# A change to a kernel

A Trainium2 kernel in raw Bass. Each change is traced through the code before it is run; then its result is given, and at the end why.

## The inputs

The reference program's inputs, by name, type and shape:

~~~text
L0_attn_x: float32 [32, 256, 128]
L0_attn_Wqkv: float32 [128, 384]
L0_attn_bqkv: float32 [384]
L0_attn_W1p: float32 [128, 64]
L0_attn_W2p: float32 [128, 64]
L0_attn_plucker_scale: float32 [16]
L0_attn_Wout: float32 [128, 128]
L0_attn_bout: float32 [128]
L0_ffn_weight_q: int8 [128, 128]
L0_ffn_weight_scale: float32 [128]
L0_ffn_bias: float32 [128]
L1_attn_Wc_down: float32 [128, 64]
L1_attn_Wq_up: float32 [64, 128]
L1_attn_Wkv_up: float32 [64, 16]
L1_attn_Wc_proj: float32 [128, 128]
L1_ffn_wqkv: float32 [2, 128, 1536]
L1_ffn_q_scale: float32 [2, 64]
L1_ffn_k_scale: float32 [2, 64]
L1_ffn_wo: float32 [2, 512, 128]
L1_ffn_ln_g: float32 [2, 128]
L1_ffn_ln_b: float32 [2, 128]
L1_ffn_w1: float32 [2, 128, 682]
L1_ffn_b1: float32 [2, 682]
L1_ffn_w2: float32 [2, 341, 128]
L1_ffn_b2: float32 [2, 128]
~~~

## The kernel

This version passes the check below. Parts that the changes do not touch are left out, as marked.

~~~python
from contextlib import ExitStack
import concourse.bass as bass
from concourse import mybir
P = 128
T = 256
NT = T // P
D = 128
H = 16
DH = D // H
R = 4
G = H // R
W = P // R
QC = 64
NC = T // QC
DEPTH = 4
QDEPTH = 6
LAG = 2
SEGS = 4
LATEST = 8
ONE = DH + 6
HW = DH + 1
NL = 6
HL = H * NL
WH = 8
WD = 64
INNER = WH * WD
WIN = 64
NW = T // WIN
HP = WH // 2
HID = 341
HCH = [(0, 128), (128, 128), (256, HID - 256)]
LN_EPS = 1e-5
Q_EPS = 1e-6
LINE_EPS2 = 1e-24
ROUND = 12582912.0
ALU = mybir.AluOpType
ACT = mybir.ActivationFunctionType
AX = mybir.AxisListType.X
# ... lines 39 to 41 left out
def build(nc, ins, out, NB, phases=("A", "B", "C0", "D0", "C1", "D1"), debug=None):
    ctx = ExitStack()
    with ctx:
        def sb(name, shape, dt=F32):
            return ctx.enter_context(nc.sbuf_tensor(name, shape, dt))
        NCONST = 19
        NSETUP = 7
        SECOND = NB + 1
# ... lines 50 to 56 left out
        def S(name):
            name = goes_on.get(name, (name,))[0]
            if name not in sems:
                sems[name] = ctx.enter_context(nc.semaphore(name))
            return sems[name]
        def at(name, count):
            return count + goes_on.get(name, (name, 0))[1] * NB
        def seen(count):
            return not isinstance(count, int) or count > 0
        def carry(eng):
            eng.sem_inc(S("carried"), 1)
        def scratch(name):
            return nc.dram_tensor(name, (NB * T, D), F32, kind="Internal").ap()
# ... lines 70 to 72 left out
        def tile_of(dram, b):
            return dram[bass.ds(b * T, T), :].rearrange("(t p) d -> p t d", p=P)
        nat = ctx.enter_context(nc.psum_tensor("nat", [P, 4, 512], F32))
        t_ps = ctx.enter_context(nc.psum_tensor("t_ps", [P, 2, 512], F32))
        bank6, bank7 = (ctx.enter_context(nc.psum_tensor(f"bank{k}", [P, 512], F32)) for k in (6, 7))
        bank4, bank5 = t_ps[:, 0], t_ps[:, 1]
        query_ps, key_ps = nat, t_ps
        ident = sb("ident", [P, P])
        ident_bf = sb("ident_bf", [P, P], BF16)
        tri_T = sb("tri_T", [P, W])
        tri = sb("tri", [P, 2, 2, QC], BF16)
        one_row = sb("one_row", [P, 1])
        neg_half = sb("neg_half", [P, 64])
# ... lines 86 to 132 left out
        lrn = sb("lrn", [P, NT * H])
        qT = sb("qT", [P, QDEPTH, G, T])
        kT = sb("kT", [P, QDEPTH, G, T])
        v_blk = sb("v_blk", [P, QDEPTH, NC, R, 2, W])
        negmax = sb("negmax", [P, R, 2, NC])
        negmax_T = sb("negmax_T", [P, W])
        pT = sb("pT", [P, 2, 2 * R * QC * (1 + 2 + 3 + 4)])
        part = sb("part", [P, 2 * T])
        inv = sb("inv", [P, NT * 2 * R, 2])
# ... lines 142 to 171 left out
        on = sb("on", [P, NT, INNER])
# ... lines 173 to 190 left out
        def bc(ap, n):
            return ap.unsqueeze(len(ap.shape)).broadcast_to(list(ap.shape) + [n])
        def pipeline(eng, step):
            def on(i):
                return tuple(0 <= i + s < NB for s in (1, 0, -1, -2))
            for i in range(-1, NB + 2):
                step(i, i % 2, on(i))
        def causal_pipeline(eng, parts):
            for g in range(-1, SECOND + NB + LATEST):
                for seg in range(SEGS):
                    for layer, part in enumerate(parts):
                        i = g - SECOND * layer
                        if i >= -1:
                            part(i, seg, lambda s: 0 <= i - s < NB,
                                 lambda s: -LAG * layer <= i - s < NB - LAG * (1 - layer))
        def key_chunk(jc):
            return T - QC * jc, 2 * R * (T * jc - QC * jc * (jc - 1) // 2)
        def query_unit(u):
            return NC - 1 - u // 2, u % 2
        def key_unit(u):
            return NC - 1 - query_unit(u)[0], 1 - u % 2
        def layer_of(n):
            return n // NB
        QUERY_AHEAD, KEY_AHEAD = 1, 0
        def query_bank(r):
            return query_ps[:, r]
        def key_bank(r):
            return key_ps[:, r % 2]
        def sp_causal(sp, layer):
            base = layer * NB
            def load(i, n, m):
                if layer == 1:
                    sp.wait_ge(S("stored"), 16 * (i + 1))
                    carry(sp)
                if seen(n - 3):
                    sp.wait_ge(S("xn"), n - 3)
                    carry(sp)
                if seen(n):
                    sp.wait_ge(S("xl"), 16 * n)
                    carry(sp)
                sp.dma_start(xt[:, m], tile_of(x_in if layer == 0 else x1_d, i)).then_inc(S("xl"), 16)
            def load_again(i, n, m):
                if seen(n - 3):
                    sp.wait_ge(S("res_a" if layer == 0 else "added"), n - 3)
                    carry(sp)
                if seen(n):
                    sp.wait_ge(S("xr"), 16 * n)
                    carry(sp)
                sp.dma_start(xr[:, m], tile_of(x_in if layer == 0 else x1_d, i)).then_inc(S("xr"), 16)
            def maxima_in(n, m):
                sp.wait_ge(S("ntr"), n + 1)
                carry(sp)
                for j in range(2):
                    for half in range(2):
                        rows = QC * j + W * half
                        to = qT[ONE:P:W, n % QDEPTH, 2 * j:2 * j + 2].rearrange("p k (c h w) -> p (k c) h w", c=NC, h=2)
                        sp.dma_start(to[:, :, half], negmax_T[rows:rows + W]).then_inc(S("neg"), 16)
            def xn_out(i, n, m):
                sp.wait_ge(S("xn"), n + 1)
                carry(sp)
                if seen(i):
                    sp.wait_ge(S("xn_stored"), 16 * i)
                    carry(sp)
                sp.dma_start(tile_of(xn_d, i), xn[:, m]).then_inc(S("xn_stored"), 16)
            def store(i, n, m):
                sp.wait_ge(S("added"), n + 1)
                carry(sp)
                if seen(n):
                    sp.wait_ge(S("stored"), 16 * n)
                    carry(sp)
                sp.dma_start(tile_of(x1_d if layer_of(n) == 0 else x2_d, n % NB), res[:, m]).then_inc(S("stored"), 16)
            def step(i, seg, on, late):
                def at_stage(s):
                    return i - s, base + i - s, (base + i - s) % DEPTH
                if (layer, seg) == (0, 0):
                    if on(4):
                        maxima_in(*at_stage(4)[1:])
                elif (layer, seg) == (0, 1):
                    if on(4):
                        load_again(*at_stage(4))
                elif (layer, seg) == (0, 2):
                    if on(-1):
                        load(*at_stage(-1))
                    if late(6):
                        store(*at_stage(6))
                elif (layer, seg) == (1, 0):
                    if on(5):
                        load_again(*at_stage(5))
                elif (layer, seg) == (1, 1):
                    if on(3):
                        maxima_in(*at_stage(3)[1:])
                elif (layer, seg) == (1, 2):
                    if on(-1):
                        load(*at_stage(-1))
                    if late(5):
                        store(*at_stage(5))
                elif (layer, seg) == (1, 3):
                    if on(0):
                        xn_out(*at_stage(0))
            return step
        x_in = ins["x"]
        def natural(dram, b):
            return dram[bass.ds(b * T, T), :].rearrange("(t p) d -> p t d", p=P)
        def load_shifted(sp, src, i, par, name):
            half = D // 2
            sp.dma_start(hs[:, par, :, 0:half], natural(src, i)[:, :, 0:half]).then_inc(S(name), 16)
            sp.dma_start(hs[1:P, par, 0, half:D], src[bass.ds(i * T, P - 1), half:D]).then_inc(S(name), 16)
            sp.dma_start(hs[:, par, 1, half:D], src[bass.ds(i * T + P - 1, P), half:D]).then_inc(S(name), 16)
# ... lines 299 to 369 left out
        def _(sp):
# ... lines 371 to 386 left out
            for layer in range(2):
                if f"C{layer}" not in phases:
                    continue
                if layer == 1:
# ... lines 391 to 401 left out
                sp.wait_ge(S("c_stored"), 16 * NB * (layer + 1))
                if f"D{layer}" not in phases:
                    continue
                pipeline(sp, sp_ffn(sp, layer))
# ... lines 406 to 413 left out
        def pool_causal(pool, layer):
            base = layer * NB
            tt = nc.gpsimd.tensor_tensor
            def rstd_of(n, m):
                pool.wait_ge(S("vare"), n + 1)
                tt(rstd[:], vare[:], neg_half[:, 0:NT], ALU.pow).then_inc(S("rstd"), 1)
            def line_differences(n, m):
                pool.wait_ge(S("prod"), n + 1)
                if seen(n):
                    pool.wait_ge(S("ql"), n)
                tt(lines[:], prod[:, 0], prod[:, 1], ALU.subtract).then_inc(S("lines"), 1)
            def line_squares(n, m):
                pool.wait_ge(S("lines"), n + 1)
                if seen(n):
                    pool.wait_ge(S("lss_raw"), n)
                tt(lines2[:], lines[:], lines[:], ALU.mult).then_inc(S("lines2"), 1)
            def line_norms(n, m):
                pool.wait_ge(S("lss"), n + 1)
                if seen(n):
                    pool.wait_ge(S("ql"), n)
                tt(lrn[:], lss[:], neg_half[:, 0:NT * H], ALU.pow).then_inc(S("lrn"), 1)
            def key_lines(n, m):
                pool.wait_ge(S("ql"), n + 1)
                tt(lines_of(ka, m), lines_of(qa, m, True), j_coef[:], ALU.mult).then_inc(S("kl"), 1)
            def residual_a(n, m):
                pool.wait_ge(S("xr"), 16 * (n + 1))
                if seen(n - 3):
                    pool.wait_ge(S("stored"), 16 * (n - 3))
                tt(res[:, m], xr[:, m], bias1[:], ALU.add).then_inc(S("res_a"), 1)
            def residual_b(n, m):
                pool.wait_ge(S("ffn"), n + 1)
                pool.wait_ge(S("res_a"), n + 1)
                tt(res[:, m], res[:, m], ffn[:, m], ALU.add).then_inc(S("res_out"), 1)
            def step(i, seg, on, late):
                def do(what, s, *args):
                    if on(s):
                        what(*args, base + i - s, (base + i - s) % DEPTH)
                if (layer, seg) == (0, 0):
                    do(rstd_of, 0)
                    do(residual_b, 5)
                    do(line_norms, 2)
                elif (layer, seg) == (0, 3):
                    do(key_lines, 2)
                    do(residual_a, 4)
                    do(line_differences, 1)
                    do(line_squares, 1)
                elif (layer, seg) == (1, 0):
                    do(rstd_of, 0)
            return step
        def pool_window(pool, layer):
            base = layer * NB
            tt = nc.gpsimd.tensor_tensor
            def step(i, par, on):
                if not on[1]:
                    return
                n = base + i
                def add_halves(t, a):
                    pool.wait_ge(S(f"c_rot{t}{a}"), n + 1)
                    tt(rot[:, t, a], rot[:, t, a], rot2[:, t, a], ALU.add).then_inc(S(f"c_rs{t}{a}"), 1)
# ... lines 473 to 491 left out
        def pool_ffn(pool, layer):
            base = layer * NB
            tt = nc.gpsimd.tensor_tensor
            def step(i, par, on):
                ahead, front, core, last = on
                n, nf = base + i - 1, base + i
                if core:
# ... lines 499 to 503 left out
                    else:
                        if seen(n):
                            pool.wait_ge(S("d_res"), at("d_res", n))
                        tt(hb[:], hx[:, 1 - par], b2[:], ALU.add).then_inc(S("d_hb"), 1)
                        if seen(i if not isinstance(i, int) else i):
                            pool.wait_ge(S("d_hb"), i if not isinstance(i, int) else i)
                        if seen(16 * i):
                            pool.wait_ge(S("d_x2"), 16 * i)
# ... lines 512 to 515 left out
                        pool.wait_ge(S("d_hn"), at("d_hn", nf + 1))
                    tt(drstd[:], dvare[:], neg_half[:, 0:NT], ALU.pow).then_inc(S("d_rstd"), 1)
            return step
        def lines_of(tile, m, turned=False):
            ap = tile[:, m].rearrange("p t h w -> p (t h) w")
            if not turned:
                return ap[:, :, DH:DH + NL]
            last = ap[:, :, DH + NL - 1:DH + NL]
            return bass.AP(last.tensor, last.offset, [list(last.ap[0]), [W, NT * H], [-1, NL]])
        @block.gpsimd
        def _(pool):
            nc.gpsimd.memset(neg_half[:], -0.5).then_inc(S("setup"), 1)
            nc.gpsimd.memset(v_blk[:], 0.0).then_inc(S("setup"), 1)
            nc.gpsimd.memset(qa[:], 0.0).then_inc(S("setup"), 1)
            nc.gpsimd.memset(ka[:], 0.0).then_inc(S("setup"), 1)
            pool.wait_ge(S("setup"), 4)
            for j in range(2):
                sums = v_blk[QC * j:QC * j + QC].rearrange("p m c r k w -> p (m c r k) w")
                nc.gpsimd.memset(sums[:, :, HW * j + DH:HW * j + DH + 1], 1.0).then_inc(S("setup"), 1)
                pool.wait_ge(S("setup"), 5 + j)
            nc.gpsimd.memset(ka[:].rearrange("p m t h w -> p (m t h) w")[:, :, ONE:ONE + 1], 1.0).then_inc(S("setup"), 1)
            pool.wait_ge(S("setup"), NSETUP)
            pool.wait_ge(S("consts_done"), 1)
            causal_pipeline(pool, [pool_causal(pool, layer) for layer in range(2)])
            for layer in range(2):
                if f"C{layer}" in phases:
                    if layer == 0:
                        pool.wait_ge(S("room"), 1)
                        nc.gpsimd.memset(wv[:], 1.0).then_inc(S("w_zeros"), 1)
                        nc.gpsimd.memset(hs[:], 0.0).then_inc(S("w_zeros"), 1)
                    pipeline(pool, pool_window(pool, layer))
                if f"D{layer}" in phases:
                    pipeline(pool, pool_ffn(pool, layer))
        mm = nc.tensor.matmul
        def pe_causal(pe, layer):
            base = layer * NB
            tr = nc.tensor.transpose
            def mask(tile, columns, which, r, j):
                rows = slice(QC * (r // 2), QC * (r // 2) + QC)
                mm(tile[QC * j:QC * j + QC, columns[0]:columns[1]].rearrange("p (k s) -> p k s", k=2)[:, :, columns[2]:columns[2] + QC],
                   ident_bf[rows, rows], tri[rows, which], start=True, stop=False, skip_group_check=True,
                   tile_position=(QC * (r // 2), QC * j))
            def query_scores(u, n, r, j, k):
                c, g, keys = query_unit(u)[0], 2 * j + k, QC * (query_unit(u)[0] + 1)
                return mm(query_bank(r)[QC * j:QC * j + QC, keys * k:keys * k + keys], qT[W * r:W * r + W, n % QDEPTH, g, QC * c:QC * c + QC],
                          kT[W * r:W * r + W, n % QDEPTH, g if layer == 0 else 0, 0:keys], start=False, stop=True,
                          skip_group_check=True, tile_position=(W * r, QC * j))
            def key_scores(u, n, r, j, k):
                jc, g, qs = key_unit(u)[0], 2 * j + k, key_chunk(key_unit(u)[0])[0]
                return mm(key_bank(r)[QC * j:QC * j + QC, qs * k:qs * k + qs],
                          kT[W * r:W * r + W, n % QDEPTH, g if layer_of(n) == 0 else 0, QC * jc:QC * jc + QC],
                          qT[W * r:W * r + W, n % QDEPTH, g, QC * jc:T], start=False, stop=True,
                          skip_group_check=True, tile_position=(W * r, QC * j))
            def scores(u, n, has_queries, has_keys):
                old = n - LAG
                if has_queries:
                    if u == 0:
                        pe.wait_ge(S("q_out"), 2 * n + 2)
                        pe.wait_ge(S("k_out"), 2 * n + 2)
                    if seen(8 * n + u - QUERY_AHEAD):
                        pe.wait_ge(S("max"), 8 * n + u - QUERY_AHEAD)
                if has_keys:
                    if u == 0:
                        pe.wait_ge(S("neg"), 64 * (old + 1))
                    if seen(8 * old + u - KEY_AHEAD):
                        pe.wait_ge(S("e"), 8 * old + u - KEY_AHEAD)
                (c, rp), (jc, kp) = query_unit(u), key_unit(u)
                keys, qs = QC * (c + 1), key_chunk(jc)[0]
                carry(pe)
                for r in range(2):
                    for j in range(2):
                        if has_queries:
                            mask(query_bank(2 * rp + r), (0, 2 * keys, QC * c), 0, 2 * rp + r, j)
                        if has_keys:
                            mask(key_bank(2 * kp + r), (0, 2 * qs, 0), 1, 2 * kp + r, j)
                for k in range(2):
                    for r in range(2):
                        for j in range(2):
                            if has_queries:
                                last_q = query_scores(u, n, 2 * rp + r, j, k)
                            if has_keys:
                                last_k = key_scores(u, old, 2 * kp + r, j, k)
                if has_queries:
                    last_q.then_inc(S("nat"), 1)
                if has_keys:
                    last_k.then_inc(S("t"), 1)
            def values(c, n, m):
                pe.wait_ge(S("e"), 8 * n + 2 * c + 2)
                if c == 0:
                    pe.wait_ge(S("v_out"), n + 1)
                    if seen(n):
                        pe.wait_ge(S("added"), n)
                jc = key_unit(2 * c)[0]
                qs, p0 = key_chunk(jc)
                for k in range(2):
                    for r in range(R):
                        at0 = p0 + qs * (2 * r + k)
                        last = mm(bank6[W * r:W * r + W, T * k + QC * jc:T * k + T], v_blk[:, n % QDEPTH, jc, r, k],
                                  pT[:, n % 2, at0:at0 + qs], start=(c == 0 and k == 0), stop=(c == NC - 1),
                                  skip_group_check=True, tile_position=(0, W * r))
                if c == NC - 1:
                    last.then_inc(S("pv"), 1)
            def part_T(n, m):
                pe.wait_ge(S("part"), n + 1)
                for t in range(NT):
                    for k in range(2):
                        last = tr(bank6[:, P * (2 * t + k):P * (2 * t + k) + P], part[:, T * k + P * t:T * k + P * t + P], ident[:])
                last.then_inc(S("part_T"), 1)
            def heads_out_T(n, m):
                pe.wait_ge(S("heads_out"), n + 1)
                for t in range(NT):
                    last = tr(bank6[:, P * t:P * t + P], heads_out[:, t], ident[:])
                last.then_inc(S("oT_ps"), 1)
            def project(n, m):
                pe.wait_ge(S("oT"), n + 1)
                for t in range(NT):
                    last = mm(bank6[:, D * t:D * t + D], oT[:, P * t:P * t + P],
                              (w_out if layer_of(n) == 0 else w_proj)[:], start=True, stop=True)
                last.then_inc(S("y"), 1)
            def tokens_T(n, m):
                if layer == 0:
                    pe.wait_ge(S("xq"), n + 1)
                    if seen(n - 1):
                        pe.wait_ge(S("k_out"), 2 * (n - 1))
                else:
                    pe.wait_ge(S("xn"), n + 1)
                    pe.wait_ge(S("k_out"), 2 * NB)
                    pe.wait_ge(S("q_out"), 2 * n)
                for t in range(NT):
                    last = tr(bank7[:, P * t:P * t + P], xn[:, m, t], ident[:])
# ... lines 646 to 650 left out
            def heads(n, m):
                pe.wait_ge(S("xT"), n + 1)
                for t in range(NT):
                    last = mm(bank7[:, T * t:T * t + T], xnT[:, m, P * t:P * t + P], w_qk[:], start=True, stop=True)
                last.then_inc(S("qk_ps"), 1)
            def line_points(n, m):
                pe.wait_ge(S("qk_out"), n + 1)
                for t in range(NT):
                    last = mm(bank7[:, P * t:P * t + P], xnT[:, m, P * t:P * t + P], w_p[:].rearrange("p a h c -> p (a h c)"),
                              start=True, stop=True)
                last.then_inc(S("L_ps"), 1)
            def values_of(n, m):
                pe.wait_ge(S("pl"), n + 1)
                for jc in range(NC):
                    for j in range(2):
                        mm(bank7[QC * j:QC * j + QC, QC * jc:QC * jc + QC], xnT[:, m, QC * jc:QC * jc + QC],
                           w_v[:].rearrange("p (r c) -> p r c", r=R)[:, :, 2 * DH * j:2 * DH * j + 2 * DH],
                           start=True, stop=True, skip_group_check=True, tile_position=(0, QC * j))
                for t in range(NT):
                    last = mm(bank7[:, T + D * t:T + D * t + D], xqT[:, m, P * t:P * t + P], w_int[:],
                              start=True, stop=True, skip_group_check=True)
                last.then_inc(S("v_ps"), 1)
            def heads_T(tile, jg, n, m, out):
                for g in (2 * jg, 2 * jg + 1):
                    for t in range(NT):
                        c0 = T * (g % 2) + P * t
                        last = tr(bank7[:, c0:c0 + P], tile[:, m, t, R * g:R * g + R], ident[:])
                last.then_inc(S(out), 1)
            def queries_T(jg, n, m):
                if jg == 0:
                    pe.wait_ge(S("ql"), n + 1)
                    pe.wait_ge(S("ffn"), min(n + 2, NB))
                else:
                    pe.wait_ge(S("q_out"), 2 * n + 1)
                heads_T(qa, jg, n, m, "q_ps")
            def keys_T(jg, n, m):
                if jg == 0:
                    pe.wait_ge(S("kl"), n + 1)
                    pe.wait_ge(S("q_out"), 2 * n + 2)
                else:
                    pe.wait_ge(S("k_out"), 2 * n + 1)
                heads_T(ka, jg, n, m, "k_ps")
            def latent(n, m):
                pe.wait_ge(S("xT"), n + 1)
                mm(bank7[0:64, 0:T], wc_down[:], xnT[:, m], start=True, stop=True).then_inc(S("lat_ps"), 1)
            def latent_kv_K(n, m):
                pe.wait_ge(S("lat_out"), n - base + 1)
                mm(bank7[:, 0:T], wk_up[:], latT[:, m], start=True, stop=True, skip_group_check=True)
            def latent_kv_V(n, m):
                for jc in range(NC):
                    for j in range(2):
                        last = mm(bank7[QC * j:QC * j + QC, T + QC * jc:T + QC * jc + QC], latT[:, m, QC * jc:QC * jc + QC],
                                  wv_up[:].unsqueeze(1).broadcast_to([64, 2 * R, DH]),
                                  start=True, stop=True, skip_group_check=True, tile_position=(0, QC * j))
                last.then_inc(S("v_ps"), 1)
            def latent_q(jg, n, m):
                if jg == 0:
                    pe.wait_ge(S("v_out"), n + 1)
                    pe.wait_ge(S("k_out"), 2 * n + 2)
                else:
                    pe.wait_ge(S("q_out"), 2 * n + 1)
                for g in (2 * jg, 2 * jg + 1):
                    last = mm(bank7[:, T * (g % 2):T * (g % 2) + T], wq_up[:, g], latT[:, m], start=True, stop=True,
                              skip_group_check=True)
                last.then_inc(S("q_ps"), 1)
            def step(i, seg, on, late):
                def do(what, s, *args):
                    if what is scores:
                        if on(s) or late(s + LAG):
                            scores(*args, base + i - s, on(s), late(s + LAG))
                    elif on(s):
                        what(*args, base + i - s, (base + i - s) % DEPTH)
                def do_late(what, s, *args):
                    if late(s):
                        what(*args, base + i - s, (base + i - s) % DEPTH)
                if (layer, seg) == (0, 0):
# ... lines 727 to 732 left out
                    do(scores, 3, 0)
                elif (layer, seg) == (0, 1):
                    do_late(part_T, 6)
                    do(tokens_T, 1)
                    do(scores, 3, 1)
                    do_late(heads_out_T, 6)
                    do(heads, 1)
                elif (layer, seg) == (0, 2):
                    do(scores, 3, 2)
                    do_late(project, 6)
# ... lines 743 to 745 left out
                    do_late(values, 5, 0)
                elif (layer, seg) == (0, 3):
                    do(scores, 3, 4)
                    do(queries_T, 2, 0)
                    do(scores, 3, 5)
                    do(queries_T, 2, 1)
                    do_late(values, 5, 1)
                elif (layer, seg) == (1, 0):
                    do_late(values, 5, 2)
                    do_late(values, 5, 3)
# ... lines 756 to 758 left out
                    do(scores, 2, 1)
                elif (layer, seg) == (1, 1):
                    do_late(heads_out_T, 5)
                    do(latent, 1)
                    do(scores, 2, 2)
                    do_late(project, 5)
                    do(latent_kv_K, 1)
                elif (layer, seg) == (1, 2):
                    do(scores, 2, 3)
                    do(latent_kv_V, 1)
                    do_late(values, 4, 0)
                    do(scores, 2, 4)
                    do(latent_q, 1, 0)
                elif (layer, seg) == (1, 3):
                    do(scores, 2, 5)
                    do_late(values, 4, 1)
# ... lines 775 to 777 left out
            return step
        slot_bank = [[nat[:, 2 * k + j] for j in range(2)] for k in range(2)]
        gate_bank = [slot_bank[0][0], slot_bank[0][1], slot_bank[1][0]]
        unit_ps = [nat[:, 2 * t:2 * t + 2] for t in range(NT)]
        front_bank = (bank4, bank5, bank6, bank7)
        def head_out(t):
            return unit_ps[t][:, :, 0:HP * (WD + 1)].rearrange("p r (h d) -> p r h d", h=HP)
        def pe_window(pe, layer):
            base = layer * NB
            tr = nc.tensor.transpose
            def score(t, n, par):
# ... lines 789 to 796 left out
                for r in range(2):
                    for j in range(2):
                        rows = slice(WD * r, WD * r + WD)
                        mm(ps[WIN * j:WIN * j + WIN, r], ident_bf[rows, rows], wmask_bf[rows, min(2 * t + j, 1)],
                           start=True, stop=False, skip_group_check=True, tile_position=(WD * r, WIN * j))
                for hp in range(HP):
                    for r in range(2):
                        for j in range(2):
                            w, rows = 2 * t + j, slice(WD * r, WD * r + WD)
                            k0, k1 = WIN * max(w - 1, 0), WIN * w + WIN
                            last = mm(ps[WIN * j:WIN * j + WIN, r, hp, 0:k1 - k0], wqT[rows, par, hp, WIN * w:WIN * w + WIN],
                                      wkT[rows, par, hp, k0:k1], start=False, stop=True, skip_group_check=True,
                                      tile_position=(WD * r, WIN * j))
                last.then_inc(S(f"c_score{t}"), 1)
            def probs_T(t, n):
                pe.wait_ge(S(f"c_exp{t}"), at(f"c_exp{t}", n + 1))
                for r in range(2):
                    for hp in range(HP):
                        last = tr(unit_ps[t][:, r, P * hp:P * hp + P], wprobs[:, t, r, hp], ident[:])
                last.then_inc(S(f"c_pT_ps{t}"), 1)
            def values(t, n, par):
                pe.wait_ge(S(f"c_pT{t}"), at(f"c_pT{t}", n + 1))
                if t == 0:
                    pe.wait_ge(S("c_v0"), n + 1)
                else:
                    pe.wait_ge(S("c_v1"), at("c_v1", n + 1))
                    pe.wait_ge(S("c_vm"), 32 * (n + 1))
                for r in range(2):
                    for hp in range(HP):
                        for j in range(2):
                            tokens = ((0, 0), (2, 1))[t][j]
                            last = mm(head_out(t)[WIN * j:WIN * j + WIN, r, hp], wpT[:, t, r, hp, WIN * j:WIN * j + WIN],
                                      wv[:, par, tokens, 2 * hp + r], start=True, stop=True, skip_group_check=True,
                                      tile_position=(0, WIN * j))
                last.then_inc(S(f"c_pv{t}"), 1)
            def out_T(t, n):
                pe.wait_ge(S(f"c_on{t}"), at(f"c_on{t}", n + 1))
                for hp in range(HP):
                    last = tr(unit_ps[t][:, 0, P * hp:P * hp + P], on[:, t, P * hp:P * hp + P], ident[:])
                last.then_inc(S(f"c_oT_ps{t}"), 1)
            def project(t, n):
                pe.wait_ge(S(f"c_oT{t}"), at(f"c_oT{t}", n + 1))
                for hp in range(HP):
                    last = mm(unit_ps[t][:, 1, 0:D], woT[:, t, hp], wo[:, hp],
                              start=(hp == 0), stop=(hp == HP - 1), skip_group_check=True)
                last.then_inc(S(f"c_y{t}"), 1)
            def qk(nf, t, a, par):
                k = 2 * (1 - a) + t
                if a == 1 and t == 1:
                    pe.wait_ge(S("c_hT"), nf + 1)
                free = f"c_qT{k}" if k < 2 else f"c_kT{k - 2}"
                if seen(nf):
                    pe.wait_ge(S(free), nf)
                mm(front_bank[k][:], hT[:, par, P * t:P * t + P], w3[:, INNER * a:INNER * a + INNER],
                   start=True, stop=True).then_inc(S(f"c_qk{t}{a}"), 1)
            def val(nf, t, par):
                pe.wait_ge(S(f"c_rot{t}1"), nf + 1)
                mm(front_bank[t][:], hT[:, par, P * t:P * t + P], w3[:, 2 * INNER:3 * INNER],
                   start=True, stop=True).then_inc(S(f"c_v{t}_ps"), 1)
            def heads_T(nf, a):
                for j in range(2):
# ... lines 858 to 872 left out
            def hidden_T(nf, par):
                pe.wait_ge(S("c_hs"), 48 * (nf + 1))
                if seen(nf):
                    pe.wait_ge(S("c_kT1"), nf)
                for t in range(NT):
                    last = tr(front_bank[3][:, P * t:P * t + P], hs[:, par, t], ident[:])
                last.then_inc(S("c_xT"), 1)
# ... lines 880 to 918 left out
        def pe_ffn(pe, layer):
            base = layer * NB
            def step(i, par, on):
                ahead, front, core, last = on
                n, nf, no, cp = base + i - 1, base + i, base + i - 2, 1 - par
                if core:
# ... lines 925 to 927 left out
                    for c, (c0, m) in enumerate(HCH):
                        mm(gate_bank[c][0:m, 0:T], w1[:, HID + c0:HID + c0 + m],
                           hnT[:, cp], start=True, stop=True, skip_group_check=True).then_inc(S(f"d_g{c}"), 1)
                if front:
                    pe.wait_ge(S("d_hn"), at("d_hn", nf + 1))
# ... lines 933 to 955 left out
        def _(pe):
            pe.wait_ge(S("consts_done"), 1)
            mm(bank6[:, 0:D], b_vrow[:], w_out[:], start=True, stop=True).then_inc(S("bv_ps"), 1)
            pe.wait_ge(S("setup_dve"), 1)
            causal_pipeline(pe, [pe_causal(pe, layer) for layer in range(2)])
# ... lines 961 to 971 left out
        def act_causal(act, layer):
            base = layer * NB
            copy = nc.scalar.copy
            def exponentials(u, n, m):
                act.wait_ge(S("t"), 8 * n + u + 1)
                if seen(n - 1):
                    act.wait_ge(S("pv"), n - 1)
                jc, kp = key_unit(u)
                qs, p0 = key_chunk(jc)
                p0 += 4 * qs * kp
                nc.scalar.activation(pT[:, n % 2, p0:p0 + 4 * qs].rearrange("p (r s) -> p r s", r=2),
                                     key_ps[:, :, 0:2 * qs], ACT.Exp).then_inc(S("e"), 1)
            def part_out(n, m):
                act.wait_ge(S("pv"), n + 1)
                if seen(n):
                    act.wait_ge(S("part_T"), n)
                copy(part[:], bank6[:]).then_inc(S("part"), 1)
            def transposed_out(n, m):
                act.wait_ge(S("oT_ps"), n + 1)
                if seen(n):
                    act.wait_ge(S("y"), n)
                copy(oT[:], bank6[:, 0:T]).then_inc(S("oT"), 1)
# ... lines 994 to 1006 left out
            def points_out(n, m):
                act.wait_ge(S("L_ps"), n + 1)
                if seen(n - 1):
                    act.wait_ge(S("prod"), n - 1)
                copy(pl[:, n % 2].rearrange("p a (t h) c -> p t a (h c)", t=NT),
                     bank7[:, 0:T].rearrange("p (t a c) -> p t a c", t=NT, a=2)).then_inc(S("pl"), 1)
            def values_out(n, m):
                act.wait_ge(S("v_ps"), n + 1)
                if seen(n - QDEPTH + 1):
                    act.wait_ge(S("pv"), n - QDEPTH + 1)
                for j in range(2):
                    rows = slice(QC * j, QC * j + QC)
                    first = v_blk[rows, n % QDEPTH, 0, 0, 0, HW * j:HW * j + 1]
                    to = bass.AP(first.tensor, first.offset, [list(first.ap[0]), [2 * W, NC * R], [W, 2], [1, DH]])
                    c0 = 0 if layer == 0 else T
                    last = copy(to, bank7[rows, c0:c0 + T].rearrange("p (a k d) -> p a k d", k=2, d=DH))
                last.then_inc(S("v_out"), 1)
            def queries_out(jg, n, m):
                act.wait_ge(S("q_ps"), 2 * n + jg + 1)
                if seen(n - QDEPTH + 1):
                    act.wait_ge(S("t"), 8 * (n - QDEPTH + 1))
                copy(qT[:, n % QDEPTH, 2 * jg:2 * jg + 2].rearrange("p g t -> p (g t)"), bank7[:]).then_inc(S("q_out"), 1)
            def keys_out(jg, n, m):
                act.wait_ge(S("k_ps"), 2 * n + jg + 1)
                if seen(n - QDEPTH + 1):
                    act.wait_ge(S("t"), 8 * (n - QDEPTH + 1))
                copy(kT[:, n % QDEPTH, 2 * jg:2 * jg + 2].rearrange("p g t -> p (g t)"), bank7[:]).then_inc(S("k_out"), 1)
            def key_out(n, m):
                act.wait_ge(S("v_ps"), n + 1)
                if seen(n - QDEPTH + 1):
                    act.wait_ge(S("t"), 8 * (n - QDEPTH + 1))
                nc.scalar.activation(kT[:, n % QDEPTH, 0], bank7[:, 0:T], ACT.Identity, bias=one_row[:]).then_inc(S("k_out"), 2)
            def step(i, seg, on, late):
                def do(what, s, *args):
                    if on(s):
                        what(*args, base + i - s, (base + i - s) % DEPTH)
                def do_late(what, s, *args):
                    if late(s):
                        what(*args, base + i - s, (base + i - s) % DEPTH)
# ... lines 1046 to 1089 left out
            def softmax(t, n, par):
                act.wait_ge(S(f"c_bias{t}"), at(f"c_bias{t}", n + 1))
                for r in range(2):
                    for hp in range(HP):
                        h = 2 * hp + r
                        last = nc.scalar.activation(wprobs[:, t, r, hp], unit_ps[t][:, r, P * hp:P * hp + P], ACT.Exp,
                                                    bias=wbias[:, t, r, hp:hp + 1], scale=q_rn[:, par, t, h:h + 1])
                last.then_inc(S(f"c_exp{t}"), 1)
            def probs_out(t, n):
                act.wait_ge(S(f"c_pT_ps{t}"), at(f"c_pT_ps{t}", n + 1))
                copy(wpT[:, t].rearrange("p r h q -> p (r h q)"),
                     unit_ps[t].rearrange("p r k -> p (r k)")).then_inc(S(f"c_pT{t}"), 1)
            def out_T(t, n):
                act.wait_ge(S(f"c_oT_ps{t}"), at(f"c_oT_ps{t}", n + 1))
                copy(woT[:, t].rearrange("p h q -> p (h q)"), unit_ps[t][:, 0]).then_inc(S(f"c_oT{t}"), 1)
            def square(nf, t, a):
                act.wait_ge(S(f"c_qk{t}{a}"), nf + 1)
                if seen(nf):
                    act.wait_ge(S("c_ss_raw"), at("c_ss_raw", 2 * nf - a))
                nc.scalar.activation(sq[:, a, t], front_bank[2 * (1 - a) + t][:], ACT.Square).then_inc(S(f"c_sq{t}{a}"), 1)
            def val_out(nf, t, par):
                act.wait_ge(S(f"c_v{t}_ps"), at(f"c_v{t}_ps", nf + 1))
                if seen(nf - 1):
                    act.wait_ge(S("c_pv1"), at("c_pv1", nf - 1))
                    act.wait_ge(S("c_vm"), 32 * (nf - 1))
                copy(wv[:, par, t, :, 0:WD], front_bank[t][:].rearrange("p (h d) -> p h d", h=WH)).then_inc(S(f"c_v{t}"), 1)
            def heads_out(nf, a, par):
                for j in range(2):
                    act.wait_ge(S(f"c_T{a}{j}"), nf + 1)
                    if seen(nf - 1):
                        act.wait_ge(S("c_score1"), at("c_score1", nf - 1))
                    copy((wkT if a else wqT)[:, par, 2 * j:2 * j + 2].rearrange("p h t -> p (h t)"),
                         front_bank[2 * a + j][:]).then_inc(S(f"c_kT{j}" if a else f"c_qT{j}"), 1)
# ... lines 1123 to 1178 left out
        def _(act):
            causal_pipeline(act, [act_causal(act, layer) for layer in range(2)])
            for layer in range(2):
                if f"C{layer}" in phases:
                    pipeline(act, act_window(act, layer))
                if f"D{layer}" in phases:
                    act.wait_ge(S("w_ready"), layer + 1)
                    pipeline(act, act_ffn(act, layer))
        def dve_causal(dve, layer):
            base = layer * NB
            v = nc.vector
            def negmax_of(u, n, m):
                dve.wait_ge(S("nat"), 8 * n + u + 1)
                if u == 0 and seen(n):
                    dve.wait_ge(S("ntr"), n)
                c, rp = query_unit(u)
                keys = QC * (c + 1)
                v.tensor_reduce(negmax[:, 2 * rp:2 * rp + 2, :, c],
                                query_ps[:, 2 * rp:2 * rp + 2, 0:2 * keys].rearrange("p r (k s) -> p r k s", k=2), axis=AX,
                                op=ALU.max, negate=True).then_inc(S("max"), 1)
            def negmax_rows(n, m):
                dve.wait_ge(S("max"), 8 * n + 8)
                if seen(n):
                    dve.wait_ge(S("neg"), 64 * n)
                v.transpose(negmax_T[:], negmax[:].rearrange("p r k c -> p (r k c)")).then_inc(S("ntr"), 1)
            def divide_a(n, m):
                dve.wait_ge(S("part_T"), n + 1)
                both = bank6[:].rearrange("p (a w) -> p a w", w=W)[:, :, 0:2 * HW].rearrange("p a (j d) -> p a j d", d=HW)
                v.reciprocal(inv[:], both[:, :, :, DH]).then_inc(S("inv"), 1)
            def divide_b(n, m):
                dve.wait_ge(S("inv"), n + 1)
                both = bank6[:].rearrange("p (a w) -> p a w", w=W)[:, :, 0:2 * HW].rearrange("p a (j d) -> p a j d", d=HW)
                for t in range(NT):
                    some = slice(2 * R * t, 2 * R * t + 2 * R)
                    last = v.tensor_tensor(heads_out[:, t].rearrange("p (j a d) -> p a j d", j=2, d=DH), both[:, some, :, 0:DH],
                                           bc(inv[:, some], DH), ALU.mult)
                last.then_inc(S("heads_out"), 1)
            def add_out(n, m):
                dve.wait_ge(S("y"), n + 1)
                if layer_of(n) == 0:
                    dve.wait_ge(S("res_out"), n + 1)
                else:
                    dve.wait_ge(S("xr"), 16 * (n + 1))
                    if seen(n - 3):
                        dve.wait_ge(S("stored"), 16 * (n - 3))
                v.tensor_tensor(res[:, m].rearrange("p t d -> p (t d)"), bank6[:, 0:T],
                                (res if layer_of(n) == 0 else xr)[:, m].rearrange("p t d -> p (t d)"),
                                ALU.add).then_inc(S("added"), 1)
            def norm_a(n, m):
                dve.wait_ge(S("xl"), 16 * (n + 1))
                for t in range(NT):
                    last = v.bn_stats(stats[:, t], xt[:, m, t])
                last.then_inc(S("stats"), 1)
                dve.wait_ge(S("stats"), n + 1)
                carry(dve)
                for t in range(NT):
                    last = v.bn_aggr(mv[:, t], stats[:, t])
                last.then_inc(S("mv"), 1)
                dve.wait_ge(S("mv"), n + 1)
                v.tensor_scalar(vare[:], mv[:, :, 1], LN_EPS, None, ALU.add).then_inc(S("vare"), 1)
            def norm_b(n, m):
                dve.wait_ge(S("rstd"), n + 1)
                if seen(n - 3):
                    dve.wait_ge(S("X_ps"), n - 3)
                if layer == 1:
                    if seen(n - base - 3):
                        dve.wait_ge(S("xn_stored"), 16 * (n - base - 3))
                for t in range(NT):
                    last = v.tensor_scalar(xn[:, m, t], xt[:, m, t], mv[:, t, 0:1], rstd[:, t:t + 1],
                                           ALU.subtract, ALU.mult)
                last.then_inc(S("xn"), 1)
            def norm_c(n, m):
                dve.wait_ge(S("xn"), n + 1)
                v.tensor_reduce(amax[:], xn[:, m], axis=AX, op=ALU.max, apply_absolute_value=True).then_inc(S("amax"), 1)
                dve.wait_ge(S("amax"), n + 1)
                v.tensor_scalar(xscale[:, m], amax[:], Q_EPS, 1.0 / 127.0, ALU.max, ALU.mult).then_inc(S("xscale"), 1)
                dve.wait_ge(S("xscale"), n + 1)
                v.reciprocal(xinv[:], xscale[:, m]).then_inc(S("xinv"), 1)
# ... lines 1257 to 1262 left out
            def heads_in(n, m):
                dve.wait_ge(S("qk_ps"), n + 1)
                if seen(n - 3):
                    dve.wait_ge(S("k_ps"), 2 * (n - 3))
                ps = bank7[:].rearrange("p (t a h d) -> p a t h d", t=NT, a=2, h=H)
                b = b_qk[:].rearrange("p t (a h d) -> p a t h d", a=2, h=H)
                v.tensor_tensor(qa[:, m, :, :, 0:DH], ps[:, 0], b[:, 0], ALU.add)
                v.tensor_tensor(ka[:, m, :, :, 0:DH], ps[:, 1], b[:, 1], ALU.add).then_inc(S("qk_out"), 1)
            def line_products(n, m):
                dve.wait_ge(S("pl"), n + 1)
                if seen(n):
                    dve.wait_ge(S("lines"), n)
                for a, b0, count, c0 in ((0, 1, 3, 0), (1, 2, 2, 3), (2, 3, 1, 5)):
                    other = pl[:, n % 2, 1, :, b0:b0 + 1]
                    turned = bass.AP(other.tensor, other.offset, [list(other.ap[0]), [-4 * NT * H, 2], [4, NT * H], [1, count]])
                    last = v.tensor_tensor(prod[:, :, :, c0:c0 + count],
                                           pl[:, n % 2, :, :, a:a + 1].broadcast_to([P, 2, NT * H, count]), turned, ALU.mult)
                last.then_inc(S("prod"), 1)
            def line_sums(n, m):
                dve.wait_ge(S("lines2"), n + 1)
                if seen(n):
                    dve.wait_ge(S("lrn"), n)
                v.tensor_reduce(lss[:], lines2[:], axis=AX, op=ALU.add).then_inc(S("lss_raw"), 1)
                dve.wait_ge(S("lss_raw"), n + 1)
                v.tensor_scalar(lss[:], lss[:], LINE_EPS2, None, ALU.max).then_inc(S("lss"), 1)
            def query_lines(n, m):
                dve.wait_ge(S("lrn"), n + 1)
                v.tensor_tensor(lines_of(qa, m), lines[:], bc(lrn[:], NL), ALU.mult).then_inc(S("ql"), 1)
            def ffn_out(n, m):
                dve.wait_ge(S("v_out"), n + 1)
                if seen(n - 3):
                    dve.wait_ge(S("res_out"), n - 3)
                for t in range(NT):
                    last = v.scalar_tensor_tensor(ffn[:, m, t], bank7[:, T + D * t:T + D * t + D], xscale[:, m, t:t + 1],
                                                  ws_b[:], ALU.mult, ALU.mult)
                last.then_inc(S("ffn"), 1)
            def latent_out(n, m):
                dve.wait_ge(S("lat_ps"), n - base + 1)
                if seen(n - 3):
                    dve.wait_ge(S("q_ps"), 2 * (n - 3))
                v.tensor_copy(latT[:, m], bank7[0:64, 0:T]).then_inc(S("lat_out"), 1)
            def step(i, seg, on, late):
                def do(what, s, *args):
                    if on(s):
                        what(*args, base + i - s, (base + i - s) % DEPTH)
                def do_late(what, s, *args):
                    if late(s):
                        what(*args, base + i - s, (base + i - s) % DEPTH)
# ... lines 1311 to 1354 left out
        def dve_window(dve, layer):
# ... lines 1356 to 1375 left out
            def square_sums(nf, a):
# ... lines 1377 to 1386 left out
                dve.wait_ge(S("c_ss_raw"), at("c_ss_raw", count + 1))
                v.tensor_scalar(wss[:, a], wss[:, a], LINE_EPS2, None, ALU.max).then_inc(S("c_ss"), 1)
            def negmax_of(t, n, par):
                dve.wait_ge(S(f"c_score{t}"), at(f"c_score{t}", n + 1))
                v.tensor_reduce(wnegmax[:, t].rearrange("p r h -> p (r h)"),
                                unit_ps[t].rearrange("p r (h k) -> p (r h) k", h=HP), axis=AX, op=ALU.max,
                                negate=True).then_inc(S(f"c_max{t}"), 1)
                dve.wait_ge(S(f"c_max{t}"), at(f"c_max{t}", n + 1))
                dve.wait_ge(S("c_rn"), at("c_rn", n + 1))
                v.tensor_tensor(wbias[:, t], wnegmax[:, t], q_rn[:, par, t].rearrange("p (h r) -> p r h", r=2),
                                ALU.mult).then_inc(S(f"c_bias{t}"), 1)
            def divide(t, n):
                dve.wait_ge(S(f"c_pv{t}"), at(f"c_pv{t}", n + 1))
                v.reciprocal(winv[:, t], head_out(t)[:, :, :, WD]).then_inc(S(f"c_inv{t}"), 1)
                dve.wait_ge(S(f"c_inv{t}"), at(f"c_inv{t}", n + 1))
                v.tensor_tensor(on[:, t].rearrange("p (h r d) -> p r h d", h=HP, r=2), head_out(t)[:, :, :, 0:WD],
                                bc(winv[:, t], WD), ALU.mult).then_inc(S(f"c_on{t}"), 1)
            def add_out(t, n, par):
                dve.wait_ge(S(f"c_y{t}"), n + 1)
                if t == 0:
                    dve.wait_ge(S("c_hx"), 16 * (n + 1))
                    if seen(16 * (n - 1)):
                        dve.wait_ge(S("c_stored"), 16 * (n - 1))
                v.tensor_tensor(hy[:, par, t], unit_ps[t][:, 1, 0:D], hx[:, par, t],
                                ALU.add).then_inc(S(f"c_added{t}"), 1)
# ... lines 1412 to 1526 left out
def laid_out(i):
    import numpy as np
    f = np.float32
    PI, PJ = [0, 0, 0, 1, 1, 2], [1, 2, 3, 2, 3, 3]
# ... lines 1531 to 1534 left out
    two = lambda a: np.concatenate([a, a], axis=1)
# ... lines 1536 to 1549 left out
    a["j_coef"] = rows(np.repeat(np.tile(np.asarray(i["L0_attn_plucker_scale"]), NT), NL).reshape(NT * H, NL))
    a["j_sign"] = rows(np.tile(np.array([1, -1, 1, 1, -1, 1], f), (NT * H, 1)))
# ... lines 1552 to 1566 left out
    a["mask_f"] = np.tile(tri, (R, 1)).astype(f)
# ... lines 1568 to 1573 left out
    both = lambda x, y: np.concatenate([x, y], axis=1)
# ... lines 1575 to 1579 left out
    a["wmask_f"] = np.tile(m, (2, 1)).astype(f)
    for l in range(2):
# ... lines 1582 to 1584 left out
        qs, ks = g("q_scale"), g("k_scale")
        swap = lambda x: np.concatenate([x[hd:], x[:hd]])
        a[f"qk_sc_{l}"] = rows(np.tile(np.stack([qs, swap(qs), ks, swap(ks)]), (NT, 1, 1)))
# ... lines 1588 to 1594 left out
        a[f"b2_{l}"] = rows(np.tile(g("b2"), (NT, 1)))
        a[f"lgb_{l}"] = np.stack([g("ln_g"), g("ln_b")], axis=1)
    return {k: np.ascontiguousarray(x) for k, x in a.items()}
def kernel(**inputs):
# ... lines 1599 to 1604 left out
    ins = {k: nc.dram_tensor(f"in_{k}", a.shape, mybir.dt.from_np(a.dtype), kind="ExternalInput").ap()
           for k, a in arrays.items()}
    out = nc.dram_tensor("out_0", (nb * T, D), F32, kind="ExternalOutput").ap()
# ... lines 1608 to 1611 left out
~~~

## The check

Each version is built for the chip and then run in the instruction-level simulator with its race detector on. The run must end, and the outputs must be finite and agree with the reference within bounds. A version can fail by a data race, a semaphore race, a deadlock, NaN or inf, wrong values, a read of memory that it has not written, or a refusal by the build. The simulator fills memory that was never written with NaN and refuses most reads of bytes that still belong to an earlier tile.

## Change 1, to the kernel above

~~~diff
--- before.py
+++ after.py
@@ -558,7 +558,7 @@
             def query_scores(u, n, r, j, k):
                 c, g, keys = query_unit(u)[0], 2 * j + k, QC * (query_unit(u)[0] + 1)
                 return mm(query_bank(r)[QC * j:QC * j + QC, keys * k:keys * k + keys], qT[W * r:W * r + W, n % QDEPTH, g, QC * c:QC * c + QC],
-                          kT[W * r:W * r + W, n % QDEPTH, g if layer == 0 else 0, 0:keys], start=False, stop=True,
+                          kT[W * r:W * r + W, n % QDEPTH, g if layer_of(n) == 0 else 0, 0:keys], start=False, stop=True,
                           skip_group_check=True, tile_position=(W * r, QC * j))
             def key_scores(u, n, r, j, k):
                 jc, g, qs = key_unit(u)[0], 2 * j + k, key_chunk(key_unit(u)[0])[0]
@@ -567,13 +567,16 @@
                           qT[W * r:W * r + W, n % QDEPTH, g, QC * jc:T], start=False, stop=True,
                           skip_group_check=True, tile_position=(W * r, QC * j))
             def scores(u, n, has_queries, has_keys):
-                old = n - LAG
+                old = n - LAG if has_keys else n
+                new = n if has_queries else old
                 if has_queries:
                     if u == 0:
                         pe.wait_ge(S("q_out"), 2 * n + 2)
                         pe.wait_ge(S("k_out"), 2 * n + 2)
                     if seen(8 * n + u - QUERY_AHEAD):
                         pe.wait_ge(S("max"), 8 * n + u - QUERY_AHEAD)
+                elif u == 0:
+                    pe.wait_ge(S("max"), 8 * n)
                 if has_keys:
                     if u == 0:
                         pe.wait_ge(S("neg"), 64 * (old + 1))
@@ -584,20 +587,18 @@
                 carry(pe)
                 for r in range(2):
                     for j in range(2):
-                        if has_queries:
-                            mask(query_bank(2 * rp + r), (0, 2 * keys, QC * c), 0, 2 * rp + r, j)
-                        if has_keys:
-                            mask(key_bank(2 * kp + r), (0, 2 * qs, 0), 1, 2 * kp + r, j)
+                        mask(query_bank(2 * rp + r), (0, 2 * keys, QC * c), 0, 2 * rp + r, j)
+                        mask(key_bank(2 * kp + r), (0, 2 * qs, 0), 1, 2 * kp + r, j)
                 for k in range(2):
                     for r in range(2):
                         for j in range(2):
-                            if has_queries:
-                                last_q = query_scores(u, n, 2 * rp + r, j, k)
-                            if has_keys:
-                                last_k = key_scores(u, old, 2 * kp + r, j, k)
-                if has_queries:
-                    last_q.then_inc(S("nat"), 1)
-                if has_keys:
+                            last_q = query_scores(u, new, 2 * rp + r, j, k)
+                            last_k = key_scores(u, old, 2 * kp + r, j, k)
+                if not has_keys:
+                    last_k.then_inc(S("nat"), 1)
+                else:
+                    if has_queries:
+                        last_q.then_inc(S("nat"), 1)
                     last_k.then_inc(S("t"), 1)
             def values(c, n, m):
                 pe.wait_ge(S("e"), 8 * n + 2 * c + 2)
~~~

### Trace

1. The diff, hunk by hunk.
   - `query_scores`: the `kT` group index is chosen by `layer_of(n)` instead of `layer`.
   - `scores`, head: `old` becomes `n` when there are no keys. A new index `new` equals `old` when there are no queries. An `elif u == 0` wait on `max` for `8 * n` is added.
   - `scores`, body: masks and scores go to both `query_ps` (banks 0-3) and `key_ps` (banks 4-5) on every call. They read `qT`, `kT`, `ident_bf` and `tri`.
   - `scores`, tail: `nat` is incremented by `last_k` when there are no keys. Otherwise `nat` rides on `last_q` if there are queries, and `t` rides on `last_k`.

2. Which calls lack one side? The PE `step` calls `scores(*args, base + i - s, on(s), late(s + LAG))` if either flag holds. `on(s)` is `0 <= i - s < NB`. `late(s)` is `-LAG * layer <= i - s < NB - LAG * (1 - layer)`.
   - Layer 0, s = 3: queries for i-3 in [0, NB). Keys need 0 <= i-5 < NB-2, so i-3 lies in [2, NB). Only n = 0 and n = 1 lack keys, and no call lacks queries.
   - Layer 1, s = 2, base NB: queries for i-2 in [0, NB). Keys need -2 <= i-4 < NB, so i-2 lies in [0, NB+2). Two values lack queries: n = 2·NB and n = 2·NB+1.

3. First hunk: does the new index change a case that ran before? Calls with queries have n in [0, NB) in layer 0 and [NB, 2·NB) in layer 1, so `layer_of(n)` equals `layer`. In the drain `new = old` is 2·NB-2 or 2·NB-1; with NB at least 2 that is layer 1, group 0, which `key_out` writes. No change in the old cases.

4. Start-up, n = 0 and 1: the extra key scores read `qT[.., n % QDEPTH]` and `kT` of the same n. Are those bytes written? At u = 0 the PE waits `q_out` for `2 * n + 2` and `k_out` for `2 * n + 2`, so both halves of both copies have landed. The row `ONE` has not yet received its maxima, but `queries_out` copied all 128 partitions from `bank7`, that row included. Written and finite.

5. Can `maxima_in` write row `ONE` of slot n while the extra key scores read it? The DMA waits `ntr` for n+1, `negmax_rows` waits `max` for 8n+8, and `negmax_of` with u = 7 waits `nat` for 8n+8. With no keys the diff puts that increment on `last_k`, the final matmul issued in the unit. The Trainium skill's TensorE page states that matmuls start and complete in program order, so `last_k` covers every read before it. Ordered.

6. Does anyone touch the key banks while the extra scores write them? `exponentials` for n = 0 waits `t` for 1, and `t` first rises on the call with n = 2, `old = 0`. The unused sums from n = 0 and 1 precede it on the same engine. Each later unit starts with `mask(...)` using `start=True` over the whole score region, so the stale sums are overwritten. For instance, u = 0 has key_unit jc = 0, qs = 256, and the mask covers the two 64-column blocks while the scores cover columns 0..511.

7. That last statement needs correction: the mask writes `columns[2]:columns[2] + QC` of each half, not all 512 columns. The outcome still holds, because `start=True` clears the written bits of the whole 2 KiB bank on that quadrant, and the scores without it overwrite where the bit is clear. `QC` = 64 rows span exactly two quadrants per j, and each j has its own mask. Values of real units are therefore untouched by the leftovers.

8. Slot reuse: `queries_out` and `keys_out` for n = 6 wait `t` for 8, which comes after n = 2's units and hence after all extra reads of slot 0. Slot 1 at n = 7 waits `t` for 16. Closed by those waits.

9. Drain, n = 2·NB: `has_queries` is false, `has_keys` true, `old = 2·NB-2`. At u = 0 the PE now runs `pe.wait_ge(S("max"), 8 * n)`, that is `max >= 16·NB`. Who raises `max`? Only `negmax_of`, once per unit: every query tile needs `nat` for `8 * n + u + 1`, and `nat` is raised 8 times for each n in [0, 2·NB). The total is 16·NB, whose last increment belongs to n = 2·NB-1, u = 7, already issued. The wait is met, and it also keeps the extra query matmuls off banks that VectorE is reading. For u = 1..7 no negmax reader remains, so the lack of a wait there harms nothing.

10. Drain, n = 2·NB+1: does the same line still hold? `scores` is entered because `late(4)` has i-4 = NB-1 < NB. `on(2)` has i-2 = NB+1, false. The `elif` asks `max >= 8 * (2·NB + 1) = 16·NB + 8`. With NB = 4, for example: max ends at 64, n = 8 waits for 64 and passes, n = 9 waits for 72. Eight more increments would need `negmax_of` at n = 2·NB, which waits `nat` for 16·NB+1. In the drain the tail increments only `t`, since `nat` is guarded by `if has_queries`. The count cannot be reached within this phase.

11. Is the trip really executed? `causal_pipeline` runs g up to `SECOND + NB + LATEST - 1` = 2·NB+8. Layer 1 has i = g - (NB+1), and i = NB+3 means g = 2·NB+4, inside the range. The call with u = 0 is among the left-out lines of `step` just before `do(scores, 2, 1)`; the key side needs it, because `exponentials` waits `8 * n + u + 1` on `t` and `values` needs all 8 of `e` per n.

12. Could a later phase raise `max` through `goes_on`? Those lines are left out. `S()` may let a window semaphore continue `max`, but such increments come after VectorE leaves its causal pipeline. The last tile, n = 2·NB-1, has its key scores in exactly the blocked call. Without them `t` stops at 8·(2·NB-1), `exponentials` never runs for it, `e` stays short, `values` cannot give `pv`, no `part_T` follows, and VectorE's `divide_a` waits on `part_T` for 2·NB. VectorE stays in the causal phase, so an aliased increment depends on the blocked wait too. The cycle is closed.

13. Remaining place: PSUM and row tiles. The both-sides path issues the same pairs of banks and tile positions as before. The extra writes in start-up and drain repeat that pattern, with r selecting distinct query banks and `r % 2` distinct key banks. Nothing new there.

14. Weighing: the start-up extras, slot reuse and first drain tile are ordered by `nat`, `t` and `max >= 16·NB`. The second drain tile waits for 16·NB+8 while only 16·NB increments exist, on every schedule. The forecast is that TensorE stops there and the run hangs with the last tile of the second layer unfinished.

Verdict before the run: it deadlocks (chance of passing: 3 in 100).

### Result

The version failed with a data race.

~~~text
PsumBankConflict: PSUM bank conflict (core 0): PE WRITE(t_ps) and the earlier PE WRITE(t_ps) both use PSUM bank 4, partitions 0-31, and nothing orders them: the earlier instruction is PE instruction #55 and engine PE is only synchronized with PE instructions through #53. PSUM collision: two Tensor Engine matmuls from different row tiles (stationary operands at SBUF partitions 64 and 0, tiling mode 64x64) write the same PSUM bank quadrant (partitions 0-63 and 0-63) without ordering. The PE array runs different row tiles of one tiling mode concurrently; on trn2 this is NRT error 1004 (PSUM_COLLISION) at 4 or more fp32 columns per matmul and silently wrong sums at 1-2 columns.
Prior Instruction I-6680 :  PE Matmult out=[dt.float32@t_ps_set:[[1024, 64], [256, 2], [1, 64]]] in=[dt.bfloat16@tri_set+16512:[[256, 64], [1, 128]], dt.bfloat16@ident_bf_set+8256:[[128, 64], [1, 64]]] start_tensor_calc=True stop_tensor_calc=False tile_size=(64, 64) tile_position=(64, 0) 
Current Instruction I-6711 :  PE Matmult out=[dt.float32@t_ps_set:[[1024, 64], [256, 2], [1, 64]]] in=[dt.bfloat16@tri_set+128:[[256, 64], [1, 128]], dt.bfloat16@ident_bf_set:[[128, 64], [1, 64]]] start_tensor_calc=True stop_tensor_calc=False tile_size=(64, 64) tile_position=(0, 0) 
~~~

## Trying a fix

The prior write is a mask from stationary partition 64 into bank 4, the current one a mask from partition 0 into the same quadrants. They are units u = 0 and u = 1 of n = 0: `kp = 1 - u % 2`, so the row tile alternates while `key_bank` reuses both banks. With keys, the `e` wait closes the previous unit; the unconditional key `mask` has no such wait at n = 0 and 1, and `max` for 8n+u-1 trails by one unit. Unit 0 of n = 2 has the same gap against unit 7 of n = 1. A repair can supply the preceding completion, which `nat` at 8n+u gives, since `last_k` raises it there. Step 10's second slip is mended too: `max` ends at 16·NB, so the drain waits for that total.

~~~diff
--- before.py
+++ after.py
@@ -577,5 +577,7 @@
                         pe.wait_ge(S("max"), 8 * n + u - QUERY_AHEAD)
                 elif u == 0:
-                    pe.wait_ge(S("max"), 8 * n)
+                    pe.wait_ge(S("max"), 16 * NB)
+                if 0 < 8 * n + u <= 8 * LAG:
+                    pe.wait_ge(S("nat"), 8 * n + u)
                 if has_keys:
                     if u == 0:
~~~

Counts 1 to 16 of `nat` each stand for a finished start-up unit, so every switch of row tile in the key banks is ordered, including the handover at n = 2. Each awaited increment was issued earlier by TensorE, if the left-out calls keep unit order as the `max` waits suggest. Both drain tiles now ask for 16·NB, which is reached. The remaining risk is a further hazard of the extra matmuls with left-out code, which seems smaller than the evidence for closure. Chance of passing: 84 in 100.

The patched version passed the check.

The pass fits the reading that a start-up unit could begin its key masks before the preceding unit had completed. The `nat` wait is real order on TensorE, so the patch cures the fault; it was not run on a chip. The wait also holds back the start-up query matmuls, whose banks do not need it; it is needed only before the first key mask. The `max` wait is unchanged, so a query unit may still run before VectorE has reduced the one before it. The order of left-out calls was assumed. The gap that the try states for unit 0 of n = 2 rests on them too: that unit waits for `k_out` at 6, and if the left-out `keys_T` calls of n = 2 come after unit 7 of n = 1, that wait already closes it. What the try calls step 10's second slip is the second fault of the change, which step 10 found; step 10 itself holds. The `16 * NB` line and the n = 2 handover were not tested alone.

## Why change 1 failed

The deciding rule, in the message and on the Trainium skill's PSUM page, is that different row tiles may not write one bank at once without synchronisation. Before the change no key matmul ran at n = 0 and 1, and query units could run one ahead because they alternate banks 0-1 and 2-3. On a chip the hazard class is real, but 23 matmuls of `scores`, besides the transposes of `tokens_T`, lie between the named masks, so harm from this pair is not settled.

The trace in hindsight. Step 13 went wrong: "The both-sides path issues the same pairs of banks and tile positions as before", "Nothing new there". It compared positions inside one call and never listed the waits between calls. Evaluating `kp` and the `max` count for u = 0 and 1 would have shown the gap.

Step 6 leaned on "precede it on the same engine", which is insufficient between row tiles: of the printed waits of the first real key unit, `max` at 15 and `neg` at 64 do not cover the last start-up unit, and whether `k_out` at 6 does depends on left-out calls. Step 14 repeats the error when it calls the start-up extras ordered by `nat`, `t` and `max`.

The deadlock of steps 10 to 12 follows from the printed counts (16·NB + 8 wanted, 16·NB made), but the first run stopped earlier, so no run has shown it. The patched version does not have it, since its wait is `16 * NB`.

To carry over. When tiled matmuls that were conditional become unconditional, list for each new call the wait that separates it from the last write to the same PSUM bank. If the two come from different row tiles of one tiling mode and write the same PSUM bank quadrant, program order on TensorE is not enough.
